# A change to a kernel

A Trainium2 kernel in Tile. Each change is traced through the code before it is run; then its result is given, and at the end why.

## The inputs

From the reference program:

~~~python
kernel_name = 'mk_xattn_ffn_d2_seqx_r4_1a9d7b'
~~~

The reference program's inputs, by name, type and shape:

~~~text
x: float32 [4, 512, 512]
ctx_1024: float32 [4, 512, 256]
L0_xattn_in_proj_w: float32 [512, 256]
L0_xattn_conv_w: float32 [512, 4]
L0_xattn_conv_b: float32 [512]
L0_xattn_x_proj_w: float32 [48, 512]
L0_xattn_dt_proj_w: float32 [512, 16]
L0_xattn_dt_proj_b: float32 [512]
L0_xattn_A_log: float32 [512, 16]
L0_xattn_D: float32 [512]
L0_ffn_gate_weight: float32 [64, 512]
L0_ffn_gate_up_proj: float32 [64, 384, 512]
L0_ffn_down_proj: float32 [64, 512, 192]
L0_ffn_similarity: float32 [64, 64]
L1_xattn_Wq: float32 [512, 2048]
L1_xattn_Wk: float32 [256, 2048]
L1_xattn_Wv: float32 [256, 2048]
L1_xattn_Wo: float32 [2048, 512]
L1_xattn_gq: float32 [128]
L1_xattn_gk: float32 [128]
L1_ffn_w1: float32 [2048, 512]
L1_ffn_w2: float32 [512, 2048]
~~~

## The kernel

This version passes the check below. Parts that the changes do not touch are left out, as marked.

~~~python
from contextlib import ExitStack
import concourse.bass as bass
import concourse.tile as tile
from concourse import mybir
from concourse._compat import with_exitstack
from concourse.masks import make_identity
F32 = mybir.dt.float32
F16 = mybir.dt.float16
BF16 = mybir.dt.bfloat16
I32 = mybir.dt.int32
U32 = mybir.dt.uint32
AF = mybir.ActivationFunctionType
ALU = mybir.AluOpType
AX = mybir.AxisListType
PSUM = bass.MemoryType.PSUM
DRAM = bass.MemoryType.DRAM
P = 128
B, S, DM = 4, 512, 512
NT = B * S // P
NC = DM // P
CTX = 256
EPS = 1e-5
DS, DC, DR = 16, 4, 16
NG = 4
E, TOPK, SEL, FI = 64, 8, 4, 192
THRESH = 0.5
FL = FI - P
FIRST, THREE = ((96, 4), (64, 16), (32, 42)), 42
ROOM = [2 * P + next((m for m, end in FIRST if i < end), 0) for i in range(E)]
BASE = [2 * i + min(i, THREE) for i in range(E + 1)]
ROWS = [sum(ROOM[:i]) for i in range(E + 1)]
NB = BASE[E]
NOV = (B * S * TOPK - (P + 1)) // P
RBITS = 14
# ... lines 35 to 40 stand in the diff
        nc = tc.nc
        self.tc, self.nc = tc, nc
        self.ident = pool.tile([P, P], F32, name="ident")
        make_identity(nc, self.ident)
        self.ones = pool.tile([P, P], F32, name="ones")
        nc.vector.memset(self.ones, 1.0)
def rsqrt(nc, pool, out, v, tag):
    shape = list(out.shape)
    r = pool.tile(shape, F32, name=f"rs_r_{tag}", tag=f"rs_r_{tag}")
    t = pool.tile(shape, F32, name=f"rs_t_{tag}", tag=f"rs_t_{tag}")
    nc.scalar.activation(t, v, AF.Sqrt)
    nc.vector.reciprocal(r, t)
    nc.vector.tensor_tensor(t, r, r, ALU.mult)
    nc.vector.tensor_tensor(t, t, v, ALU.mult)
    nc.vector.tensor_scalar(t, t, -0.5, 1.5, ALU.mult, ALU.add)
    nc.vector.tensor_tensor(out, r, t, ALU.mult)
def layernorm_stats(nc, pool, xs, tag):
    n = len(xs)
    mv = pool.tile([P, n, 2], F32, name=f"mv_{tag}", tag=f"mv_{tag}")
    for i, x in enumerate(xs):
        st = pool.tile([P, 6], F32, name=f"st_{tag}", tag=f"st_{tag}")
        nc.vector.bn_stats(st, x)
        nc.vector.bn_aggr(mv[:, i, :], st)
    ve = pool.tile([P, n], F32, name=f"ve_{tag}", tag=f"ve_{tag}")
    nc.vector.tensor_scalar(ve, mv[:, :, 1], EPS, None, ALU.add)
    rstd = pool.tile([P, n], F32, name=f"rstd_{tag}", tag=f"rstd_{tag}")
# ... lines 67 to 218 stand in the diff
def moe_phase(ctx, cm, x_all, w):
    tc, nc = cm.tc, cm.nc
    keep = ctx.enter_context(tc.tile_pool(name="b_keep", bufs=1))
    dp = ctx.enter_context(tc.tile_pool(name="b_dram", bufs=1, space=DRAM))
    xn_dram = dp.tile([B * S, DM], F32, name="xn_dram")
    y_dram = dp.tile([ROWS[E], DM], F32, name="y_dram")
    z_dram = dp.tile([NOV * P, DM], F32, name="z_dram")
    r = dict(wk=keep.tile([P, NT, TOPK], F32, name="wk"),
             pos=keep.tile([P, NT, TOPK], I32, name="pos"),
             tok=keep.tile([P, NB], I32, name="tok"),
             widx=keep.tile([P, E], I32, name="widx"),
             idxf=keep.tile([P, NT, TOPK], F32, name="idxf"),
             wo=keep.tile([P, NT, TOPK], F32, name="wo"),
             inner=keep.tile([P, NT, TOPK], F32, name="inner"),
             over=keep.tile([P, NT, TOPK], F32, name="over"),
             nov=keep.tile([E, 1], F32, name="nov"),
             room=keep.tile([E, 1], F32, name="room"),
             many=keep.tile([1, 1], I32, name="many"))
    route(cm, x_all, w, xn_dram, r)
    experts(cm, w, xn_dram, y_dram, r["tok"], r["widx"])
    many = nc.values_load(r["many"][0:1, 0:1], min_val=0, max_val=NOV)
    with tc.If(many > 0):
        rest(cm, x_all, w, xn_dram, z_dram, r, many)
    wk, pos = r["wk"], r["pos"]
    combine(cm, x_all, y_dram, wk, pos)
@with_exitstack
def combine(ctx, cm, x_all, y_dram, wk, pos):
    tc, nc = cm.tc, cm.nc
    gp = ctx.enter_context(tc.tile_pool(name="b_comb", bufs=8))
    for t in range(NT):
        for k in range(TOPK):
            yg = gather(nc, gp, "yg", DM, y_dram[:, :], pos[:, t, k:k + 1])
            nc.vector.scalar_tensor_tensor(x_all[:, t, :], yg, wk[:, t, k:k + 1],
                                           x_all[:, t, :], ALU.mult, ALU.add)
@with_exitstack
def route(ctx, cm, x_all, w, xn_dram, r):
    tc, nc = cm.tc, cm.nc
    wk, pos, tok, idxf = (r[n] for n in ("wk", "pos", "tok", "idxf"))
    cp = ctx.enter_context(tc.tile_pool(name="r_const", bufs=1))
    p2 = ctx.enter_context(tc.tile_pool(name="r_p2", bufs=2))
    p4 = ctx.enter_context(tc.tile_pool(name="r_p4", bufs=4))
    ps = ctx.enter_context(tc.tile_pool(name="r_ps", bufs=2, space=PSUM))
    p1 = ctx.enter_context(tc.tile_pool(name="r_p1", bufs=1, space=PSUM))
# ... lines 262 to 266 left out
    def iota(shape, name, pattern, base=0, mult=0):
        t = cp.tile(shape, I32, name=f"{name}_i")
        gp.iota(t, pattern=pattern, base=base, channel_multiplier=mult)
        return t
    def as_float(t, name, dtype=F32):
        f = cp.tile(list(t.shape), dtype, name=name)
# ... lines 273 to 279 left out
    before = cp.tile([P, P], F32, name="before")
    gp.affine_select(out=before, in_=cm.ones, pattern=[[1, P]], compare_op=ALU.is_gt, fill=0.0,
# ... lines 282 to 284 left out
    mv, rstd = layernorm_stats(nc, cp, [x_all[:, t, :] for t in range(NT)], "b")
    top = cp.tile([P, NT, TOPK], F32, name="top")
    idx = cp.tile([P, NT, TOPK], U32, name="idx")
    for t in range(NT):
        xn = p2.tile([P, DM], F32, name="xn")
        vec.tensor_scalar(xn, x_all[:, t, :], mv[:, t, 0:1], rstd[:, t:t + 1],
                          ALU.subtract, ALU.mult)
        nc.sync.dma_start(xn_dram[t * P:(t + 1) * P, :], xn)
        pt = ps.tile([P, NC, P], F32, name="pt")
        for c in range(NC):
            nc.tensor.transpose(pt[:, c, :], xn[:, c * P:(c + 1) * P], cm.ident)
        xT = p2.tile([P, NC, P], F32, name="xT")
        nc.scalar.copy(xT, pt)
        pl = ps.tile([P, E], F32, name="pl")
        for c in range(NC):
            nc.tensor.matmul(pl, xT[:, c, :], gwT[:, c, :], start=c == 0, stop=c == NC - 1)
        nmx = p4.tile([P, 1], F32, name="nmx")
        vec.tensor_reduce(nmx, pl, AX.X, ALU.max, negate=True)
        probs = p4.tile([P, E], F32, name="probs")
        tot = p4.tile([P, 1], F32, name="tot")
        nc.scalar.activation(probs, pl, AF.Exp, bias=nmx, accum_out=tot)
# ... lines 306 to 313 left out
    vec.tensor_tensor(wk, top, ssum.unsqueeze(2).to_broadcast([P, NT, TOPK]), ALU.mult)
    vec.tensor_copy(idxf, idx)
    def onehot(k, name="oh"):
        oh = p4.tile([P, NT, E], F32, name=name)
        vec.tensor_tensor(oh, idxf[:, :, k:k + 1].to_broadcast([P, NT, E]), bmid(iota_e, NT),
# ... lines 319 to 324 left out
    def small_psum(shape):
        return p1.tile(shape, F32, name="psmall", tag="psmall")
# ... lines 327 to 332 left out
    sums = []
    for name, k0, k1 in (("prim", 0, SEL), ("sec", SEL, TOPK)):
# ... lines 335 to 341 left out
        sums.append(over_tiles(cnt, f"sum_{name}"))
        if name == "prim":
            cnt_all = cnt
    prim_c = column(sums[0], cm.ones[:, 0:1], "prim_c", E)
    sec_c = column(sums[1], cm.ones[:, 0:1], "sec_c", E)
    prow = small_psum([E, E])
    nc.tensor.matmul(prow, cm.ones[:, 0:E], sums[0], start=True, stop=True)
# ... lines 349 to 352 left out
    vec.tensor_scalar(pm, pm, 1.0, 3e38, ALU.subtract, ALU.mult)
# ... lines 354 to 395 left out
    at = cp.tile([E, E], F32, name="at")
# ... lines 397 to 400 left out
    nc.tensor.matmul(pperm, lanes, at, start=True, stop=True)
    rows = cp.tile([P, E], F32, name="rows")
# ... lines 403 to 428 left out
    row = cp.tile([P, NT, E], F32, name="row")
# ... lines 430 to 439 left out
    shape = [P, NT, TOPK]
# ... lines 441 to 486 left out
class Expert:
    def __init__(self, cm, wp, sp, ps, pg, w, xn_dram):
        self.cm, self.nc = cm, cm.nc
        self.wp, self.sp, self.ps, self.pg = wp, sp, ps, pg
# ... lines 491 to 501 left out
    def turn_x(self, s):
        nc = self.nc
        s["xT"] = self.sp.tile([P, NC, 3 * P], F32, name="xT")
        for j, n in enumerate(s["n"]):
            pt = self.ps.tile([P, NC, P], F32, name="pt")
# ... lines 507 to 511 left out
    def gate_up(self, s):
        nc, n = self.nc, sum(s["n"])
        pgs = []
        for m in range(3):
            pg = self.pg.tile([P, 3 * P], F32, name="pg")
# ... lines 517 to 523 left out
        nc.scalar.activation(sg[FL:, 1, 0:n], pgs[1][0:FL, 0:n], AF.Silu)
        nc.vector.tensor_tensor(h[FL:, 1, 0:n], sg[FL:, 1, 0:n], pgs[1][FL:, 0:n], ALU.mult)
        nc.vector.tensor_tensor(h[:, 0, 0:n], sg[:, 0, 0:n], pgs[2][:, 0:n], ALU.mult)
    def down(self, s, outs):
        nc = self.nc
        for j, (n, out) in enumerate(zip(s["n"], outs)):
            po = self.ps.tile([P, DM], F32, name="po")
            rows = slice(j * P, j * P + n)
            nc.tensor.matmul(po[0:n, :], s["h"][:, 0, rows], s["wd"][:, 0, :], start=True,
                             stop=False)
            nc.tensor.matmul(po[0:n, :], s["h"][FL:, 1, rows], s["wd"][FL:, 1, :], start=False,
                             stop=True)
            yo = self.sp.tile([P, DM], F32, name="yo")
            (nc.scalar.copy if j == 1 else nc.vector.tensor_copy)(yo[0:n, :], po[0:n, :])
            nc.sync.dma_start(out, yo[0:n, :])
@with_exitstack
def experts(ctx, cm, w, xn_dram, y_dram, tok, widx):
    tc, nc = cm.tc, cm.nc
    wp = ctx.enter_context(tc.tile_pool(name="e_w", bufs=4))
    sp = ctx.enter_context(tc.tile_pool(name="e_s", bufs=2))
    ps = ctx.enter_context(tc.tile_pool(name="e_ps", bufs=2, space=PSUM))
    pg = ctx.enter_context(tc.tile_pool(name="e_pg", bufs=4, space=PSUM))
    ex = Expert(cm, wp, sp, ps, pg, w, xn_dram)
    st = {}
    def blocks(i):
        return [(BASE[i] + j, min(P, ROOM[i] - j * P)) for j in range(BASE[i + 1] - BASE[i])]
    def rows(i):
        ends = list(range(ROWS[i], ROWS[i + 1], P)) + [ROWS[i + 1]]
        return zip(ends, ends[1:])
    for i in range(E + 2):
        if i < E:
            st[i] = ex.load(widx[:, i:i + 1], [tok[0:n, j:j + 1] for j, n in blocks(i)])
            ex.turn_x(st[i])
        if 1 <= i <= E:
            ex.gate_up(st[i - 1])
        if i >= 2:
            ex.down(st.pop(i - 2), [y_dram[r0:r1, :] for r0, r1 in rows(i - 2)])
@with_exitstack
def rest(ctx, cm, x_all, w, xn_dram, z_dram, r, many):
    tc, nc = cm.tc, cm.nc
    vec, gp = nc.vector, nc.gpsimd
    cp = ctx.enter_context(tc.tile_pool(name="o_const", bufs=1))
    p2 = ctx.enter_context(tc.tile_pool(name="o_p2", bufs=2))
    shape = [P, NT, TOPK]
    def iota(shape, name, pattern, mult=0, dtype=F32):
        t = cp.tile(shape, I32, name=f"o_{name}_i")
        gp.iota(t, pattern=pattern, base=0, channel_multiplier=mult)
        f = cp.tile(shape, dtype, name=f"o_{name}")
# ... lines 572 to 581 left out
    with tc.tile_pool(name="o_ps", bufs=1, space=PSUM) as ps:
        ends = []
        for name, op in (("before", ALU.is_gt), ("upto", ALU.is_ge)):
            m = cp.tile([E, E], F32, name=f"o_{name}")
            gp.affine_select(out=m, in_=cm.ones[0:E, 0:E], pattern=[[1, E]], compare_op=op,
                             fill=0.0, base=0, channel_multiplier=-1)
            pp = ps.tile([E, 1], F32, name=f"o_p{name}", tag="o_small")
# ... lines 589 to 591 left out
            ends.append(e)
        shift = cp.tile([E, 1], F32, name="o_shift")
        vec.tensor_scalar(shift, ends[0], float(P), r["room"], ALU.mult, ALU.subtract)
        diag = cp.tile([E, E], F32, name="o_diag")
        vec.tensor_scalar(diag, cm.ident[0:E, 0:E], shift, None, ALU.mult)
        pd = ps.tile([P, E], F32, name="o_pd", tag="o_small")
        nc.tensor.matmul(pd, cm.ones[0:E, :], diag, start=True, stop=True)
        shifts = cp.tile([P, E], F32, name="o_shifts")
        vec.tensor_copy(shifts, pd)
        row = cp.tile(shape, F32, name="o_row")
        for k in range(TOPK):
            oh = p2.tile([P, NT, E], F32, name="o_oh")
            vec.tensor_tensor(oh, r["idxf"][:, :, k:k + 1].to_broadcast([P, NT, E]),
                              bmid(iota_e, NT), ALU.is_equal)
            vec.tensor_tensor(oh, oh, bmid(shifts, NT), ALU.mult)
            vec.tensor_reduce(row[:, :, k:k + 1], oh, AX.X, ALU.add)
        vec.tensor_tensor(row, row, r["inner"], ALU.add)
        vec.tensor_scalar(row, row, float(1 << 15), None, ALU.add)
        vec.tensor_tensor(row, row, r["over"], ALU.mult)
        vec.tensor_scalar(row, row, float(1 << 15), None, ALU.subtract)
        rowz = cp.tile(shape, F32, name="o_rowz")
        vec.tensor_scalar(rowz, row, 0.0, None, ALU.max)
        pos = cp.tile(shape, I32, name="o_pos")
        vec.tensor_copy(pos, rowz)
        rowi = cp.tile(shape, I32, name="o_rowi")
        vec.tensor_copy(rowi, row)
        parts = []
        for name, op, by in (("blk", ALU.arith_shift_right, 7), ("lin", ALU.bitwise_and, P - 1)):
            ti = cp.tile(shape, I32, name=f"o_{name}_i")
            vec.tensor_scalar(ti, rowi, by, None, op)
            f = cp.tile(shape, F32, name=f"o_{name}")
            vec.tensor_copy(f, ti)
            parts.append(f)
        ptok = ps.tile([P, NOV], F32, name="o_ptok")
        for t in range(NT):
            for k in range(TOPK):
                ob = p2.tile([P, NOV], F16, name="o_ob")
                vec.tensor_scalar(ob, iota_b16, parts[0][:, t, k:k + 1], None, ALU.is_equal)
                ol = p2.tile([P, P], F16, name="o_ol")
                vec.tensor_scalar(ol, iota_p16, parts[1][:, t, k:k + 1], tokf[:, t:t + 1],
# ... lines 632 to 635 left out
        done = cp.tile([E, NOV], F32, name="o_done")
        vec.tensor_scalar(done, iota_b[0:E, :], ends[1], None, ALU.is_ge)
        pe = ps.tile([P, NOV], F32, name="o_pe")
        nc.tensor.matmul(pe, cm.ones[0:E, :], done, start=True, stop=True)
        rows = cp.tile([P, NOV], F32, name="o_rows")
        vec.tensor_scalar(rows, pe, float(E - 1), None, ALU.min)
        vec.tensor_scalar(rows, rows, float(P), lane, ALU.mult, ALU.add)
        vec.tensor_copy(widx, rows)
    zero = cp.tile([P, DM], F32, name="o_zero")
    vec.memset(zero, 0.0)
    for j in range(NOV):
        nc.sync.dma_start(z_dram[j * P:(j + 1) * P, :], zero)
    wp = ctx.enter_context(tc.tile_pool(name="o_w", bufs=1))
    ps = ctx.enter_context(tc.tile_pool(name="o_eps", bufs=1, space=PSUM))
    pg = ctx.enter_context(tc.tile_pool(name="o_pg", bufs=3, space=PSUM))
    ex = Expert(cm, wp, wp, ps, pg, w, xn_dram)
    with tc.For_i(0, many, 1) as i:
        at = wp.tile([P, 2], I32, name="o_at")
        vec.tensor_copy(at[:, 0:1], tok[:, bass.ds(i, 1)])
        vec.tensor_copy(at[:, 1:2], widx[:, bass.ds(i, 1)])
        s = ex.load(at[:, 1:2], [at[:, 0:1]])
        ex.turn_x(s)
        ex.gate_up(s)
# ... lines 659 to 665 stand in the diff
    p2 = ctx.enter_context(tc.tile_pool(name="c_p2", bufs=2))
    p3 = ctx.enter_context(tc.tile_pool(name="c_p3", bufs=3))
    small = ctx.enter_context(tc.tile_pool(name="c_small", bufs=4))
    pmm = ctx.enter_context(tc.tile_pool(name="c_pmm", bufs=2, space=PSUM))
    psc = ctx.enter_context(tc.tile_pool(name="c_psc", bufs=2, space=PSUM))
    ptr = ctx.enter_context(tc.tile_pool(name="c_ptr", bufs=2, space=PSUM))
# ... lines 672 to 677 stand in the diff
    gkq = cp.tile([HD, 1], F32, name="gkq")
    nc.vector.tensor_scalar(gkq, gains[:, 0:1], gains[:, 1:2], HD ** -0.5, ALU.mult, ALU.mult)
    mv, rstd = layernorm_stats(nc, cp, [x_all[:, t, :] for t in range(NT)], "c")
    xnT = cp.tile([P, NC, B * S], F32, name="xnT")
    for t in range(NT):
        xn = p2.tile([P, DM], F32, name="xn", tag="kn")
        nc.vector.tensor_scalar(xn, x_all[:, t, :], mv[:, t, 0:1], rstd[:, t:t + 1],
                                ALU.subtract, ALU.mult)
        pt = ptr.tile([P, NC, P], F32, name="pt")
        for c in range(NC):
            nc.tensor.transpose(pt[:, c, :], xn[:, c * P:(c + 1) * P], cm.ident)
        nc.scalar.copy(xnT[:, :, t * P:(t + 1) * P], pt)
    def keys_values(b, wt):
# ... lines 691 to 697 stand in the diff
                                 stop=c == KC - 1)
            kn = p2.tile([P, HG, HD], F32, name="kn")
            nc.scalar.copy(kn.rearrange("p h d -> p (h d)"), pk)
            sq = p2.tile([P, HG, HD], F32, name="ksq", tag="sq")
            nc.gpsimd.tensor_tensor(sq, kn, kn, ALU.mult)
            ms = small.tile([P, HG], F32, name="kms")
            nc.vector.tensor_reduce(ms, sq, AX.X, ALU.add)
            nc.vector.tensor_scalar(ms, ms, 1.0 / HD, EPS, ALU.mult, ALU.add)
            rk = small.tile([P, HG], F32, name="rk")
            rsqrt(nc, small, rk, ms, "k")
            nc.vector.tensor_tensor(kn, kn, rk.unsqueeze(2).to_broadcast([P, HG, HD]), ALU.mult)
            pt = ptr.tile([P, HG, P], F32, name="pkt", tag="pt")
            for h in range(HG):
                nc.tensor.transpose(pt[:, h, :], kn[:, h, :], cm.ident)
            nc.vector.tensor_scalar(kT[:, :, kc * P:(kc + 1) * P], pt, gkq, None, ALU.mult)
            pv = pmm.tile([P, W4], F32, name="pv", tag="pmm")
            for c in range(KC):
                nc.tensor.matmul(pv, ctxT[:, c, b, at], wt["Wv"][:, c, :], start=c == 0,
                                 stop=c == KC - 1)
            nc.scalar.copy(v[:, kc, :], pv)
        return kT, v
    def queries(b, h, wt):
        pq = pmm.tile([HD, S], F32, name="pq", tag="pmm")
        for c in range(NC):
            nc.tensor.matmul(pq, wt["Wq"][:, c, h * HD:(h + 1) * HD],
                             xnT[:, c, b * S:(b + 1) * S], start=c == 0, stop=c == NC - 1)
        qT = p2.tile([HD, S], F32, name="qT")
        nc.scalar.copy(qT, pq)
        sq = p2.tile([HD, S], F32, name="qsq", tag="sq")
        nc.gpsimd.tensor_tensor(sq, qT, qT, ALU.mult)
        pss = pav.tile([P, S // P], F32, name="pss")
        for i in range(S // P):
            nc.tensor.matmul(pss[:, i:i + 1], sq[:, i * P:(i + 1) * P], cm.ones[:, 0:1],
                             start=True, stop=True)
        ms = small.tile([P, S // P], F32, name="qms")
        nc.vector.tensor_scalar(ms, pss, 1.0 / HD, EPS, ALU.mult, ALU.add)
        rq = small.tile([P, S // P], F32, name="rq")
        rsqrt(nc, small, rq, ms, "q")
        return qT, rq
    def scores(kT, h, qT, rq, i):
        pscore = psc.tile([P, S], F32, name="psc")
        nc.tensor.matmul(pscore, qT[:, i * P:(i + 1) * P], kT[:, h, :], start=True, stop=True)
        mx = small.tile([P, 1], F32, name="mx")
        nc.vector.tensor_reduce(mx, pscore, AX.X, ALU.max, negate=True)
        nc.vector.tensor_tensor(mx, mx, rq[:, i:i + 1], ALU.mult)
        e = p3.tile([P, S], F32, name="e")
        tot = small.tile([P, 1], F32, name="tot")
        nc.scalar.activation(e, pscore, AF.Exp, bias=mx, scale=rq[:, i:i + 1], accum_out=tot)
# ... lines 746 to 748 left out
    def turn(e, eT, i):
        pt = ptr.tile([P, S // P, P], F32, name="pet", tag="pt")
        for kc in range(S // P):
            nc.tensor.transpose(pt[:, kc, :], e[:, kc * P:(kc + 1) * P], cm.ident)
        (nc.vector.tensor_copy if i % 2 else nc.scalar.copy)(eT[:, :, i * P:(i + 1) * P], pt)
    def values(eT, v, h, oT):
        po = pav.tile([HD, S], F32, name="po")
        for kc in range(S // P):
            nc.tensor.matmul(po, v[:, kc, h * HD:(h + 1) * HD], eT[:, kc, :], start=kc == 0,
                             stop=kc == S // P - 1)
        nc.scalar.copy(oT[:, h, :], po)
    def project(b, oT, wt):
        for i in range(S // P):
            px = pmm.tile([P, DM], F32, name="px", tag="pmm")
            for h in range(HG):
                nc.tensor.matmul(px, oT[:, h, i * P:(i + 1) * P], wt["Wo"][:, h, :],
                                 start=h == 0, stop=h == HG - 1)
            xv = x_all[:, b * NC + i, :]
            nc.vector.tensor_tensor(xv, xv, px, ALU.add)
    def load(g):
        cols = slice(g * W4, (g + 1) * W4)
        wt = {}
        for n, kk, pool in (("Wk", KC, p1), ("Wv", KC, p1), ("Wq", NC, p2)):
            wt[n] = pool.tile([P, kk, W4], F32, name=n)
            nc.sync.dma_start(wt[n], w[n][:, cols].rearrange("(c p) e -> p c e", p=P))
        wt["Wo"] = p1.tile([P, HG, DM], F32, name="Wo")
        nc.sync.dma_start(wt["Wo"], w["Wo"][cols, :].rearrange("(h p) e -> p h e", p=P))
        return wt
    tail = None
    for g in range(H // HG):
        wt = load(g)
        for b in range(B):
            kT, v = keys_values(b, wt)
            oT = p2.tile([HD, HG, S], F32, name="oT")
            for h in range(HG):
                qT, rq = queries(b, h, wt)
                eT = p2.tile([P, S // P, S], F32, name="eT")
# ... lines 786 to 788 left out
                for i in range(S // P):
                    if i + 1 < S // P:
                        es.append(scores(kT, h, qT, rq, i + 1))
                    turn(es[i], eT, i)
                def tail(eT=eT, v=v, h=h, oT=oT, b=b, wt=wt):
                    values(eT, v, h, oT)
                    if h == HG - 1:
                        project(b, oT, wt)
    tail()
def quantize(nc, pool, out, x, scale, lo, hi, name, on_act=False):
    t = pool.tile(list(x.shape), F32, name=f"q_{name}")
    nc.vector.tensor_scalar(t, x, scale, hi, ALU.mult, ALU.min)
    nc.vector.tensor_scalar(t, t, lo, MAGIC, ALU.max, ALU.add)
    if on_act:
        nc.scalar.activation(out, t, AF.Copy, bias=-MAGIC)
# ... lines 804 to 806 left out
def ffn_phase(ctx, cm, x_all, out, w):
    tc, nc = cm.tc, cm.nc
    cp = ctx.enter_context(tc.tile_pool(name="d_const", bufs=1))
    psum = ctx.enter_context(tc.tile_pool(name="d_ps", bufs=2, space=PSUM))
    ptr = ctx.enter_context(tc.tile_pool(name="d_ptr", bufs=1, space=PSUM))
    NH = DH // P
    w1 = cp.tile([P, NC, DH], BF16, name="w1")
    w2 = cp.tile([P, NH, DM], BF16, name="w2")
    wmean = []
    with tc.tile_pool(name="d_load", bufs=1) as lp, tc.tile_pool(name="d_q", bufs=2) as qp:
        srcs = []
        for n, kk in (("w1T", NC), ("w2T", NH)):
# ... lines 819 to 821 left out
            srcs.append(t)
        for t, dst, n in zip(srcs, (w1, w2), ("1", "2")):
# ... lines 824 to 830 left out
            nc.tensor.matmul(pm, cm.ones, one, start=True, stop=True)
            m = cp.tile([P, 1], F32, name=f"wmean{n}")
            nc.vector.tensor_scalar(m, pm, 1.0 / (DM * DH), EPS, ALU.mult, ALU.max)
            wmean.append(m)
# ... lines 835 to 839 left out
    p2 = ctx.enter_context(tc.tile_pool(name="d_p2", bufs=2))
    small = ctx.enter_context(tc.tile_pool(name="d_small", bufs=4))
    identb = cp.tile([P, P], BF16, name="identb")
    nc.vector.tensor_copy(identb, cm.ident)
    mv, rstd = layernorm_stats(nc, cp, [x_all[:, t, :] for t in range(NT)], "d")
    def scales(x, wm, name):
        mx = small.tile([P, 1], F32, name=f"mx{name}")
        nc.vector.tensor_reduce(mx, x, AX.X, ALU.max, apply_absolute_value=True)
        nc.vector.tensor_scalar(mx, mx, EPS, None, ALU.max)
        sc = small.tile([P, 1], F32, name=f"sc{name}")
        nc.vector.reciprocal(sc, mx)
        nc.vector.tensor_scalar(sc, sc, 127.0, None, ALU.mult)
        de = small.tile([P, 1], F32, name=f"de{name}")
        nc.vector.tensor_scalar(de, mx, 1.0 / 127.0, wm, ALU.mult, ALU.mult)
        return sc, de
    def turn(q, n, name):
        qT = p2.tile([P, n, P], BF16, name=f"T{name}")
        for s in range(0, n, 8):
            m = min(8, n - s)
            pt = ptr.tile([P, m, P], BF16, name=f"pt{name}{s}")
            for c in range(m):
                nc.tensor.transpose(pt[:, c, :], q[:, (s + c) * P:(s + c + 1) * P], identb)
            nc.vector.tensor_copy(qT[:, s:s + m, :], pt)
        return qT
    def first(t):
        xn = p2.tile([P, DM], F32, name="xn")
        nc.vector.tensor_scalar(xn, x_all[:, t, :], mv[:, t, 0:1], rstd[:, t:t + 1],
                                ALU.subtract, ALU.mult)
        sc, de = scales(xn, wmean[0], "a")
        xq = p2.tile([P, DM], BF16, name="xq")
        quantize(nc, p2, xq, xn, sc, -128.0, 127.0, "x")
        xT = turn(xq, NC, "x")
        hid = p2.tile([P, DH], F32, name="hid")
        for n in range(DH // 512):
            ph = psum.tile([P, 512], F32, name="ph")
            for c in range(NC):
                nc.tensor.matmul(ph, xT[:, c, :], w1[:, c, n * 512:(n + 1) * 512],
                                 start=c == 0, stop=c == NC - 1)
            nc.scalar.activation(hid[:, n * 512:(n + 1) * 512], ph, AF.Gelu, scale=de)
        return hid
    def second(t, hid):
        sc, de = scales(hid, wmean[1], "b")
        hq = p2.tile([P, DH], BF16, name="hq")
        quantize(nc, p2, hq, hid, sc, -128.0, 127.0, "h")
        hT = turn(hq, NH, "h")
        po = psum.tile([P, DM], F32, name="po")
        for c in range(NH):
            nc.tensor.matmul(po, hT[:, c, :], w2[:, c, :], start=c == 0, stop=c == NH - 1)
        y = p2.tile([P, DM], F32, name="y")
        nc.vector.scalar_tensor_tensor(y, po, de, x_all[:, t, :], ALU.mult, ALU.add)
        nc.sync.dma_start(out[t * P:(t + 1) * P, :], y)
    hid = first(0)
    for t in range(NT):
        now = hid
        if t + 1 < NT:
            hid = first(t + 1)
        second(t, now)
@with_exitstack
def whole(ctx, tc, io):
# ... lines 899 to 916 stand in the diff
    import concourse.bacc as bacc
    from concourse.bass_utils import run_bass_kernel_spmd
    def get(name):
        return np.asarray(inputs[name])
    def per_part(name):
        return get(name).reshape(-1, P).T
    a, f, c, d = "L0_xattn_", "L0_ffn_", "L1_xattn_", "L1_ffn_"
    cols = np.r_[0:FI, FI + P:2 * FI, FI:FI + P]
    down = get(f + "down_proj").transpose(0, 2, 1)
    arrays = {
        "x": get("x").reshape(B * S, DM),
# ... lines 928 to 937 stand in the diff
        "gate_up": get(f + "gate_up_proj")[:, cols, :].reshape(E, 2 * FI, NC, P)
        .transpose(0, 3, 2, 1).reshape(E * P, NC * 2 * FI),
        "down": np.stack([down[:, 0:P], np.concatenate([down[:, P:]] * 2, axis=1)], axis=2)
        .reshape(E * P, 2 * DM),
        "similarity": get(f + "similarity"),
        "Wq": get(c + "Wq"),
        "Wk": get(c + "Wk"),
        "Wv": get(c + "Wv"),
        "Wo": get(c + "Wo"),
        "gq": get(c + "gq").reshape(HD, 1),
        "gk": get(c + "gk").reshape(HD, 1),
        "w1T": get(d + "w1").T,
        "w2T": get(d + "w2").T,
    }
    arrays = {n: np.ascontiguousarray(v) for n, v in arrays.items()}
    nc = bacc.Bacc("TRN2", target_bir_lowering=False, num_devices=1)
    io = {n: nc.dram_tensor(n, v.shape, mybir.dt.from_np(v.dtype), kind="ExternalInput").ap()
          for n, v in arrays.items()}
    io["out"] = nc.dram_tensor("out", (B * S, DM), F32, kind="ExternalOutput").ap()
    with tile.TileContext(nc) as tc:
        whole(tc, io)
    r = run_bass_kernel_spmd(nc, [arrays], core_ids=[0])
    return r.results[0]["out"].reshape(B, S, DM)
~~~

## The check

Each version is built for the chip and then run in the instruction-level simulator with its race detector on. The run must end, and the outputs must be finite and agree with the reference within bounds. A version can fail by a data race, a semaphore race, a deadlock, NaN or inf, wrong values, a read of memory that it has not written, or a refusal by the build. The simulator fills memory that was never written with NaN and refuses most reads of bytes that still belong to an earlier tile. Tile gives a tile its slot at its first write; tiles of one tag take their slots in the order in which the code first writes them, while other ready work may be reordered; a deadlock over slots is found when the kernel is built. The race detector takes semaphore waits and drains, with what follows from them, as order. Queue order serves between TensorE's matmuls and transposes, except in the row-tile case below; on another engine it does not order a compute instruction's write after an earlier compute instruction's read, whatever the distance. It also counts as data races, when nothing orders them, two engines on one PSUM bank and 32-partition quadrant, reads included; two matmuls from different row tiles of one tiling mode into one bank and quadrant; and two Pool instructions in which different Q7 cores both read or both write the same 16 partitions, the cores being counted from each operand's start partition. A wait on an engine's compute instruction covers its earlier compute instructions. Most reads of SBUF or PSUM bytes last written under another tensor's name are refused, padding included.

## Change 1, to the kernel above

~~~diff
--- before.py
+++ after.py
@@ -35,6 +35,7 @@
 H, HD = 16, 128
 HG = 4
 DH = 2048
+RESET = 1e30
 MAGIC = 12582912.0
 class Common:
     def __init__(self, tc, pool):
@@ -67,152 +68,298 @@
     rsqrt(nc, pool, rstd, ve, tag)
     return mv, rstd
 @with_exitstack
-def ssm_phase(ctx, cm, x_all, ctxT, w):
+def ssm_phase(ctx, cm, x_all, w):
     tc, nc = cm.tc, cm.nc
+    pool = {n: ctx.enter_context(tc.tile_pool(name=f"a_p{n}", bufs=n)) for n in (1, 2, 3, 4, 5, 6)}
     cp = ctx.enter_context(tc.tile_pool(name="a_const", bufs=1))
-    p1 = ctx.enter_context(tc.tile_pool(name="a_p1", bufs=1))
-    p2 = ctx.enter_context(tc.tile_pool(name="a_p2", bufs=2))
-    p3 = ctx.enter_context(tc.tile_pool(name="a_p3", bufs=3))
-    p4 = ctx.enter_context(tc.tile_pool(name="a_p4", bufs=4))
-    p5 = ctx.enter_context(tc.tile_pool(name="a_p5", bufs=5))
-    p6 = ctx.enter_context(tc.tile_pool(name="a_p6", bufs=6))
     small = ctx.enter_context(tc.tile_pool(name="a_small", bufs=2))
     dp = ctx.enter_context(tc.tile_pool(name="a_dram", bufs=1, space=DRAM))
-    ps = ctx.enter_context(tc.tile_pool(name="a_ps", bufs=2, space=PSUM))
+    ps = ctx.enter_context(tc.tile_pool(name="a_ps", bufs=1, space=PSUM))
     py = ctx.enter_context(tc.tile_pool(name="a_py", bufs=2, space=PSUM))
-    pda = ctx.enter_context(tc.tile_pool(name="a_pda", bufs=4, space=PSUM))
+    pda = ctx.enter_context(tc.tile_pool(name="a_pda", bufs=2, space=PSUM))
     KC = CTX // P
-    wcv = cp.tile([P, KC, DC, DM], F32, name="wcv")
-    winT = p4.tile([P, KC, DM], F32, name="winT", tag="bb")
-    nc.scalar.dma_start(winT, w["in_proj_wT"].rearrange("(k p) e -> p k e", p=P))
-    cw = p4.tile([P, DC, DM], F32, name="cw", tag="cb")
-    nc.scalar.dma_start(cw, w["conv_wT"].unsqueeze(0).to_broadcast([P, DC, DM]))
-    for k in range(KC):
-        nc.vector.tensor_tensor(wcv[:, k], winT[:, k:k + 1, :].to_broadcast([P, DC, DM]), cw,
-                                ALU.mult)
+    NP = DS // 2
+    R = 64
+    def load_x(b):
+        nc.sync.dma_start(x_all[:, b * NC:(b + 1) * NC, :],
+                          w["x"][b * S:(b + 1) * S, :].rearrange("(c p) d -> p c d", p=P))
+    winT = pool[4].tile([P, KC, DM], F32, name="winT", tag="bb")
+    nc.sync.dma_start(winT, w["in_proj_wT"].rearrange("(k p) e -> p k e", p=P))
     vecs = {}
-    for n in ("conv_b", "dt_proj_b", "D"):
-        t = vecs[n] = cp.tile([P, NC], F32, name=f"v_{n}")
+    for n, shape in (("conv_w", [P, NC, DC]), ("conv_b", [P, NC]), ("D", [P, NC])):
+        t = vecs[n] = cp.tile(shape, F32, name=f"v_{n}")
         nc.scalar.dma_start(t, w[n])
     negA = cp.tile([P, NC, DS], F32, name="negA")
     nc.scalar.dma_start(negA, w["A_log"].rearrange("(c p) n -> p c n", p=P))
-    xpT = cp.tile([P, NC, DR + 2 * DS], F32, name="xpT")
-    nc.scalar.dma_start(xpT, w["x_proj_wT"].rearrange("(c p) k -> p c k", p=P))
-    dtT = cp.tile([DR, DM], F32, name="dtT")
-    nc.scalar.dma_start(dtT, w["dt_proj_wT"])
+    xpT = cp.tile([P, NC, R], F32, name="xpT")
+    nc.vector.memset(xpT[:, :, DR:R // 2], 0.0)
+    for at, rows_ in ((slice(0, DR), slice(0, DR)), (slice(R // 2, R), slice(DR, DR + 2 * DS))):
+        nc.scalar.dma_start(xpT[:, :, at],
+                            w["x_proj_wT"][:, rows_].rearrange("(c p) k -> p c k", p=P))
+    dtT = cp.tile([DR + 1, DM], F32, name="dtT")
+    nc.scalar.dma_start(dtT[0:DR, :], w["dt_proj_wT"])
+    nc.scalar.dma_start(dtT[DR:, :], w["dt_proj_b"])
     nc.scalar.activation(negA, negA, AF.Exp)
-    nc.vector.tensor_scalar(negA, negA, -1.0, None, ALU.mult)
-    bc_dram = dp.tile([B, 2 * DS, S], F32, name="bc_dram")
+    nc.vector.tensor_scalar(negA, negA, -1.0, -1e-27, ALU.mult, ALU.min)
+    half = cp.tile([P, NC], F32, name="half")
+    nc.vector.memset(half, -0.5)
+    bc_dram = dp.tile([B, R // 2, S], F32, name="bc_dram")
+    wcv_dram = dp.tile([P, KC, DC, DM], F32, name="wcv_dram")
     st = {}
+    def load_ctx(b):
+        t = pool[2].tile([P, KC, S + DC - 1], F32, name="ctxb")
+        nc.vector.memset(t[:, :, 0:DC - 1], 0.0)
+        nc.sync.dma_start(t[:, :, DC - 1:],
+                          w["ctxT"][:, b * S:(b + 1) * S].rearrange("(k p) s -> p k s", p=P))
+        st[b] = dict(ctx=t, w=[], u=[], gz=[], delta=[], du=[], bb=[], cb=[],
+                     mv=small.tile([P, NC, 2], F32, name="mv"))
+    def load_wcv(b, c):
+        t = pool[2].tile([P, KC, DC, P], F32, name="wcvc")
+        nc.sync.dma_start(t, wcv_dram[:, :, :, c * P:(c + 1) * P])
+        st[b]["w"].append(t)
+    def conv(b, c, parts):
+        s = st[b]
+        if 0 in parts:
+            s["pin"] = ps.tile([P, S], F32, name="pin")
+        for i in parts:
+            k, j = divmod(i, DC)
+            nc.tensor.matmul(s["pin"], s["w"][c][:, k, j, :], s["ctx"][:, k, j:j + S], start=i == 0,
+                             stop=i == KC * DC - 1)
+    def take_conv(b, c):
+        u = pool[6].tile([P, S], F32, name="u")
+        nc.scalar.activation(u, st[b]["pin"], AF.Identity, bias=vecs["conv_b"][:, c:c + 1])
+        st[b]["u"].append(u)
+    def conv_0(c):
+        s = st[0]
+        pin = (ps if c % 2 else py).tile([P, S], F32, name="pin0", tag="pa" if c % 2 else "yT")
+        for k in range(KC):
+            nc.tensor.matmul(pin, winT[:, k, c * P:(c + 1) * P], s["ctx"][:, k, DC - 1:],
+                             start=k == 0, stop=k == KC - 1)
+        xin = pool[2].tile([P, S + DC - 1], F32, name="xin", tag="wcvc")
+        nc.gpsimd.memset(xin[:, 0:DC - 1], 0.0)
+        nc.scalar.copy(xin[:, DC - 1:], pin)
+        u = pool[6].tile([P, S], F32, name="u")
+        nc.vector.tensor_scalar(u, xin[:, DC - 1:], vecs["conv_w"][:, c, DC - 1:],
+                                vecs["conv_b"][:, c:c + 1], ALU.mult, ALU.add)
+        for j in range(DC - 1):
+            nc.vector.scalar_tensor_tensor(u, xin[:, j:j + S], vecs["conv_w"][:, c, j:j + 1], u,
+                                           ALU.mult, ALU.add)
+        nc.scalar.activation(u, u, AF.Silu)
+        s["u"].append(u)
+    def fold():
+        cw = pool[4].tile([P, DC, DM], F32, name="cw", tag="cb")
+        nc.sync.dma_start(cw, w["conv_wT"].unsqueeze(0).to_broadcast([P, DC, DM]))
+        for k, tag in enumerate(("bb", "cb")):
+            t = pool[4].tile([P, DC, DM], F32, name=f"wcv{k}", tag=tag)
+            nc.gpsimd.tensor_tensor(t, winT[:, k:k + 1, :].to_broadcast([P, DC, DM]), cw,
+                                    ALU.mult)
+            nc.sync.dma_start(wcv_dram[:, k], t)
+    def silu_u(b):
+        for u in st[b]["u"]:
+            nc.scalar.activation(u, u, AF.Silu)
+    def stats(b, c):
+        sts = small.tile([P, 6], F32, name="st_a")
+        nc.vector.bn_stats(sts, x_all[:, b * NC + c, :])
+        nc.vector.bn_aggr(st[b]["mv"][:, c, :], sts)
+    def norm(b):
+        s = st[b]
+        ve = small.tile([P, NC], F32, name="ve_a")
+        nc.gpsimd.tensor_scalar(ve, s["mv"][:, :, 1], EPS, None, ALU.add)
+        s["rstd"] = small.tile([P, NC], F32, name="rstd_a")
+        nc.gpsimd.tensor_tensor(s["rstd"], ve, half, ALU.pow)
+        s["nmr"] = small.tile([P, NC], F32, name="nmr")
+        nc.gpsimd.tensor_tensor(s["nmr"], s["mv"][:, :, 0], s["rstd"], ALU.mult)
+        nc.gpsimd.tensor_scalar(s["nmr"], s["nmr"], -1.0, None, ALU.mult)
+    def silu_gz(b):
+        s = st[b]
+        for c in range(NC):
+            gz = pool[5].tile([P, S], F32, name="gz")
+            nc.scalar.activation(gz, x_all[:, b * NC + c, :], AF.Silu, bias=s["nmr"][:, c:c + 1],
+                                 scale=s["rstd"][:, c:c + 1])
+            s["gz"].append(gz)
     def project(b):
-        xs = [x_all[:, b * NC + c, :] for c in range(NC)]
-        mv, rstd = layernorm_stats(nc, small, xs, "a")
-        nmr = small.tile([P, NC], F32, name="nmr")
-        nc.vector.tensor_tensor(nmr, mv[:, :, 0], rstd, ALU.mult)
-        nc.vector.tensor_scalar(nmr, nmr, -1.0, None, ALU.mult)
-        us, gzs = [], []
+        pd = st[b]["pd"] = ps.tile([R, S], F32, name="pd", tag="pa")
         for c in range(NC):
-            pin = ps.tile([P, S], F32, name="pin", tag="pa")
-            i = 0
-            for k in range(KC):
-                for j in range(DC):
-                    nc.tensor.matmul(pin, wcv[:, k, j, c * P:(c + 1) * P],
-                                     ctxT[:, k, b, j:j + S], start=i == 0,
-                                     stop=i == KC * DC - 1)
-                    i += 1
-            u = p6.tile([P, S], F32, name="u")
-            nc.scalar.activation(u, pin, AF.Silu, bias=vecs["conv_b"][:, c:c + 1])
-            us.append(u)
-        for c in range(NC):
-            gz = p6.tile([P, S], F32, name="gz")
-            nc.scalar.activation(gz, xs[c], AF.Silu, bias=nmr[:, c:c + 1], scale=rstd[:, c:c + 1])
-            gzs.append(gz)
-        pd = ps.tile([DR + 2 * DS, S], F32, name="pd", tag="pa")
-        for c in range(NC):
-            nc.tensor.matmul(pd, xpT[:, c, :], us[c], start=c == 0, stop=c == NC - 1)
-        xd = p1.tile([DR + 2 * DS, S], F32, name="xd")
-        nc.scalar.copy(xd, pd)
-        nc.sync.dma_start(bc_dram[b], xd[DR:, :])
-        st[b] = dict(u=us, gz=gzs, xd=xd, delta=[], du=[])
-    def steps(b, c):
+            nc.tensor.matmul(pd, xpT[:, c, :], st[b]["u"][c], start=c == 0, stop=c == NC - 1)
+    def take_project(b):
+        xd = st[b]["xd"] = pool[1].tile([R, S], F32, name="xd")
+        nc.scalar.activation(xd, st[b]["pd"], AF.Identity, bias=cm.ident[0:R, DR:DR + 1])
+        nc.sync.dma_start(bc_dram[b], xd[R // 2:, :])
+    def rows(b, g):
+        for name, row in (("bb", g * NG), ("cb", DS + g * NG)):
+            t = pool[4].tile([P, NG, S], F32, name=name, tag=name)
+            nc.sync.dma_start(
+                t, bc_dram[b, row:row + NG, :].unsqueeze(0).to_broadcast([P, NG, S]))
+            st[b][name].append(t)
+    def steps_a(b, c):
         s = st[b]
-        pdt = ps.tile([P, S], F32, name="pdt", tag="pa")
-        nc.tensor.matmul(pdt, dtT[:, c * P:(c + 1) * P], s["xd"][0:DR, :], start=True, stop=True)
-        bias = vecs["dt_proj_b"][:, c:c + 1]
-        delta = p5.tile([P, S], F32, name="delta")
-        ln = p1.tile([P, S], F32, name="ln")
-        wt = p1.tile([P, S], F32, name="wt")
-        nc.scalar.activation(delta, pdt, AF.Relu, bias=bias)
-        nc.scalar.activation(pdt, pdt, AF.Abs, bias=bias)
-        nc.scalar.activation(pdt, pdt, AF.Exp, scale=-1.0)
-        nc.vector.tensor_scalar(wt, pdt, 1.0, None, ALU.add)
-        nc.scalar.activation(ln, wt, AF.Ln)
-        nc.vector.scalar_tensor_tensor(pdt, wt, 1.0, pdt, ALU.subtract, ALU.subtract)
-        nc.vector.tensor_tensor(pdt, ln, pdt, ALU.subtract)
-        nc.vector.tensor_tensor(delta, delta, pdt, ALU.add)
-        du = p5.tile([P, S], F32, name="du")
+        pdt = s["pdt"] = ps.tile([P, S], F32, name="pdt", tag="pa")
+        nc.tensor.matmul(pdt, dtT[:, c * P:(c + 1) * P], s["xd"][0:DR + 1, :], start=True,
+                         stop=True)
+        e, wt = (pool[1].tile([P, S], F32, name=n) for n in ("e", "wt"))
+        s["e"], s["wt"] = e, wt
+        nc.scalar.activation(e, pdt, AF.Abs)
+        nc.scalar.activation(e, e, AF.Exp, scale=-1.0)
+        nc.scalar.activation(wt, e, AF.Identity, bias=cm.ones[:, 0:1])
+    def steps_ln(b):
+        s = st[b]
+        s["ln"] = (pool[1].tile([P, S], F32, name="ln") if b == 0 else
+                   ps.tile([P, S], F32, name="ln", tag="pin"))
+        nc.scalar.activation(s["ln"], s["wt"], AF.Ln)
+    def steps_b(b, c):
+        s = st[b]
+        e, wt, ln = s["e"], s["wt"], s["ln"]
+        nc.vector.scalar_tensor_tensor(e, wt, 1.0, e, ALU.subtract, ALU.subtract)
+        nc.vector.tensor_tensor(e, ln, e, ALU.subtract)
+        delta = pool[5].tile([P, S], F32, name="delta")
+        nc.vector.scalar_tensor_tensor(delta, s["pdt"], 0.0, e, ALU.max, ALU.add)
+        du = pool[5].tile([P, S], F32, name="du")
         nc.gpsimd.tensor_tensor(du, delta, s["u"][c], ALU.mult)
+        nc.gpsimd.memset(delta[:, 0:1], RESET)
         s["delta"].append(delta)
         s["du"].append(du)
-    def rows(b):
-        bbs, cbs = [], []
-        for g in range(DS // NG):
-            bb = p4.tile([P, NG, S], F32, name="bb", tag="bb")
-            cb = p4.tile([P, NG, S], F32, name="cb", tag="cb")
-            for t, row in ((bb, g * NG), (cb, DS + g * NG)):
-                nc.sync.dma_start(
-                    t, bc_dram[b, row:row + NG, :].unsqueeze(0).to_broadcast([P, NG, S]))
-            bbs.append(bb)
-            cbs.append(cb)
-        st[b].update(bb=bbs, cb=cbs)
-    def recur(b, c):
+    seq = [(b, c, i) for b in range(B) for c in range(NC) for i in range(NP)]
+    dBus, dAs, hcs, yTs = {}, {}, {}, {}
+    def inputs(q):
+        if q < len(seq):
+            b, c, i = seq[q]
+            j = i % 2 * 2
+            dBus[q] = pool[3].tile([P, 2, S], F32, name="dBu")
+            nc.gpsimd.tensor_tensor(dBus[q], st[b]["bb"][i // 2][:, j:j + 2, :],
+                                    st[b]["du"][c].unsqueeze(1).to_broadcast([P, 2, S]), ALU.mult)
+    def decays(q):
+        if q < len(seq):
+            b, c, i = seq[q]
+            dAs[q] = pda.tile([P, 2, S], F32, name="dA")
+            for j in range(2):
+                n = 2 * i + j
+                nc.scalar.activation(dAs[q][:, j, :], st[b]["delta"][c], AF.Exp,
+                                     scale=negA[:, c, n:n + 1])
+    def scan(q):
+        b, c, i = seq[q]
+        j = i % 2 * 2
+        cb = st[b]["cb"][i // 2][:, j:j + 2, :]
+        hc = hcs[q] = pool[4].tile([P, 2, S], F32, name="hc")
+        dA, dBu = dAs.pop(q), dBus.pop(q)
+        on_pool = i in (0, 2, 4)
+        h = hc if on_pool else dA
+        flat = [t.rearrange("p a s -> p (a s)") for t in (h, dA, dBu)]
+        nc.vector.tensor_tensor_scan(*flat, 0.0, ALU.mult, ALU.add)
+        (nc.gpsimd if on_pool else nc.vector).tensor_tensor(hc, h, cb, ALU.mult)
+    def turn_onto(yT, t, first, last):
+        for lc in range(NC):
+            nc.tensor.matmul(yT[:, lc, :], t[:, lc * P:(lc + 1) * P], cm.ident,
+                             is_transpose=True, start=first and lc == 0, stop=last,
+                             skip_group_check=True)
+    def sums(q):
+        if q < 0:
+            return
+        b, c, i = seq[q]
+        if i == 0:
+            yTs[b, c] = py.tile([P, NC, P], F32, name="yT")
+        hc = hcs.pop(q)
+        for j in range(2):
+            turn_onto(yTs[b, c], hc[:, j, :], i == 0 and j == 0, i == NP - 1 and j == 1)
+        if i == 4:
+            turn_onto(yTs[b, c], st[b]["Du"], False, False)
+    def direct(b, c):
+        st[b]["Du"] = pool[1].tile([P, S], F32, name="Du")
+        nc.scalar.activation(st[b]["Du"], st[b]["u"][c], AF.Copy, scale=vecs["D"][:, c:c + 1])
+    def gate(b, c):
         s = st[b]
-        u, gz, delta, du = (s[n][c] for n in ("u", "gz", "delta", "du"))
-        y = py.tile([P, S], F32, name="y")
-        for g in range(DS // NG):
-            bb, cb = s["bb"][g], s["cb"][g]
-            for j in range(NG):
-                n = g * NG + j
-                if j % 2 == 0:
-                    dBu = p3.tile([P, 2, S], F32, name="dBu")
-                    nc.gpsimd.tensor_tensor(dBu, bb[:, j:j + 2, :],
-                                            du.unsqueeze(1).to_broadcast([P, 2, S]), ALU.mult)
-                hc = p3.tile([P, S], F32, name="hc")
-                dA = pda.tile([P, S], F32, name="dA")
-                nc.scalar.activation(dA, delta, AF.Exp, scale=negA[:, c, n:n + 1])
-                if j + 1 < NG:
-                    nc.vector.tensor_tensor_scan(dA, dA, dBu[:, j % 2, :], 0.0, ALU.mult, ALU.add)
-                    nc.vector.tensor_tensor(hc, dA, cb[:, j, :], ALU.mult)
-                else:
-                    hs = p2.tile([P, S], F32, name="hs")
-                    nc.vector.tensor_tensor_scan(hs, dA, dBu[:, j % 2, :], 0.0, ALU.mult, ALU.add)
-                    nc.gpsimd.tensor_tensor(hc, hs, cb[:, j, :], ALU.mult)
-                nc.tensor.matmul(y, cm.ident, hc, start=n == 0, stop=n == DS - 1)
-        yg = p1.tile([P, S], F32, name="yg")
-        nc.vector.scalar_tensor_tensor(yg, u, vecs["D"][:, c:c + 1], y, ALU.mult, ALU.add)
-        nc.gpsimd.tensor_tensor(yg, yg, gz, ALU.mult)
-        pt = ps.tile([P, NC, P], F32, name="pt", tag="pa")
+        pg = ps.tile([P, NC, P], F32, name="pgz", tag="pa")
         for lc in range(NC):
-            nc.tensor.transpose(pt[:, lc, :], yg[:, lc * P:(lc + 1) * P], cm.ident)
+            nc.tensor.transpose(pg[:, lc, :], s["gz"][c][:, lc * P:(lc + 1) * P], cm.ident)
+        s["pgz"] = pg
+    def take_gate(b, c):
+        s = st[b]
+        s["gzT"] = pool[1].tile([P, NC, P], F32, name="gzT")
+        nc.scalar.copy(s["gzT"], s["pgz"])
+    def result(b, c):
+        t = pool[1].tile([P, NC, P], F32, name="yg")
+        nc.vector.tensor_tensor(t, yTs.pop((b, c)), st[b]["gzT"], ALU.mult)
         xv = x_all[:, b * NC:(b + 1) * NC, c * P:(c + 1) * P]
-        nc.vector.tensor_tensor(xv, xv, pt, ALU.add)
+        nc.gpsimd.tensor_tensor(xv, xv, t, ALU.add)
+    def ahead(b, s):
+        if s % 4 == 0 and 4 <= s <= 16:
+            take_conv(b, s // 4 - 1)
+        if s < 16:
+            conv(b, s // 4, (s % 4 * 2, s % 4 * 2 + 1))
+        if s in (4, 8):
+            load_wcv(b, s // 4 + 1)
+        if s == 17:
+            silu_u(b)
+            for c in range(NC):
+                stats(b, c)
+            norm(b)
+        if s == 18:
+            project(b)
+        if s == 19:
+            take_project(b)
+        if s in (22, 24, 26, 28):
+            steps_b(b, (s - 22) // 2)
+        if s in (20, 22, 24, 26):
+            steps_a(b, (s - 20) // 2)
+        if s in (21, 23, 25, 27):
+            steps_ln(b)
+        if s == 28:
+            silu_gz(b)
+        if s == 20 and b + 1 < B:
+            start(b + 1)
+        if s in (26, 28, 30, 31):
+            rows(b, (26, 28, 30, 31).index(s))
+    def start(b):
+        load_ctx(b)
+        load_wcv(b, 0)
+        load_wcv(b, 1)
+    load_ctx(0)
+    load_x(0)
+    for c in range(NC):
+        conv_0(c)
+    fold()
     project(0)
-    rows(0)
+    take_project(0)
+    for g in range(DS // NG):
+        rows(0, g)
+    for b in range(1, B):
+        load_x(b)
     for c in range(NC):
-        steps(0, c)
-    for b in range(B):
-        for c in range(NC):
-            recur(b, c)
-            if b + 1 < B:
-                if c == 1:
-                    project(b + 1)
-                elif c == 2:
-                    steps(b + 1, 0)
-                    steps(b + 1, 1)
-                elif c == 3:
-                    rows(b + 1)
-                    steps(b + 1, 2)
-                    steps(b + 1, 3)
+        stats(0, c)
+    norm(0)
+    steps_a(0, 0)
+    steps_ln(0)
+    steps_b(0, 0)
+    decays(0)
+    inputs(0)
+    inputs(1)
+    start(1)
+    SL = NC * NP
+    for q, (b, c, i) in enumerate(seq):
+        inputs(q + 2)
+        decays(q + 1)
+        if i == 2 and q > 2:
+            result(*seq[q - 3][:2])
+        scan(q)
+        if i == 3:
+            direct(b, c)
+        if q == 0:
+            silu_gz(0)
+        if q in (4, 6, 13):
+            steps_b(0, len(st[0]["du"]))
+        if q in (2, 4, 11):
+            steps_a(0, len(st[0]["du"]))
+        if q in (3, 5, 12):
+            steps_ln(0)
+        late = 6 if c == NC - 1 or q < NP else 1
+        if i == late + 1:
+            take_gate(b, c)
+        if b + 1 < B:
+            ahead(b + 1, q % SL)
+        if i == late:
+            gate(b, c)
+        sums(q - 1)
+    sums(len(seq) - 1)
+    result(B - 1, NC - 1)
 def bmid(ap, n):
     return ap.unsqueeze(1).to_broadcast([ap.shape[0], n, ap.shape[1]])
 @with_exitstack
@@ -659,7 +806,7 @@
         ex.down(s, [z_dram[bass.ds(i * P, P), :]])
     combine(cm, x_all, z_dram, r["wo"], pos)
 @with_exitstack
-def attn_phase(ctx, cm, x_all, ctxT, w):
+def attn_phase(ctx, cm, x_all, w):
     tc, nc = cm.tc, cm.nc
     cp = ctx.enter_context(tc.tile_pool(name="c_const", bufs=1))
     p1 = ctx.enter_context(tc.tile_pool(name="c_p1", bufs=1))
@@ -672,6 +819,9 @@
     pav = ctx.enter_context(tc.tile_pool(name="c_pav", bufs=1, space=PSUM))
     W4 = HG * HD
     KC = CTX // P
+    ctxT = cp.tile([P, KC, B, S], F32, name="ctxT")
+    nc.sync.dma_start(ctxT.rearrange("p k b s -> p k (b s)"),
+                      w["ctxT"].rearrange("(k p) s -> p k s", p=P))
     gains = cp.tile([HD, 2], F32, name="gains")
     nc.sync.dma_start(gains[:, 0:1], w["gq"])
     nc.sync.dma_start(gains[:, 1:2], w["gk"])
@@ -691,7 +841,7 @@
         kT = p2.tile([HD, HG, S], F32, name="kT")
         v = p2.tile([P, S // P, W4], F32, name="v")
         for kc in range(S // P):
-            at = slice(DC - 1 + kc * P, DC - 1 + (kc + 1) * P)
+            at = slice(kc * P, (kc + 1) * P)
             pk = pmm.tile([P, W4], F32, name="pk", tag="pmm")
             for c in range(KC):
                 nc.tensor.matmul(pk, ctxT[:, c, b, at], wt["Wk"][:, c, :], start=c == 0,
@@ -899,18 +1049,11 @@
     nc = tc.nc
     keep = ctx.enter_context(tc.tile_pool(name="keep", bufs=1))
     x_all = keep.tile([P, NT, DM], F32, name="x_all")
-    ctxT = keep.tile([P, CTX // P, B, S + DC - 1], F32, name="ctxT")
-    nc.vector.memset(ctxT[:, :, :, 0:DC - 1], 0.0)
-    for b in range(B):
-        cols = slice(b * S, (b + 1) * S)
-        nc.sync.dma_start(x_all[:, b * NC:(b + 1) * NC, :],
-                          io["x"][cols, :].rearrange("(c p) d -> p c d", p=P))
-        for k in range(CTX // P):
-            nc.sync.dma_start(ctxT[:, k, b, DC - 1:], io["ctxT"][k * P:(k + 1) * P, cols])
     cm = Common(tc, keep)
-    ssm_phase(cm, x_all, ctxT, io)
+    with tc.manual_schedule():
+        ssm_phase(cm, x_all, io)
     moe_phase(cm, x_all, io)
-    attn_phase(cm, x_all, ctxT, io)
+    attn_phase(cm, x_all, io)
     ffn_phase(cm, x_all, io["out"], io)
 def kernel(**inputs):
     import numpy as np
@@ -928,10 +1071,11 @@
         "ctxT": get("ctx_1024").reshape(B * S, CTX).T,
         "in_proj_wT": get(a + "in_proj_w").T,
         "conv_wT": get(a + "conv_w").T,
+        "conv_w": get(a + "conv_w").reshape(NC, P, DC).transpose(1, 0, 2),
         "conv_b": per_part(a + "conv_b"),
         "x_proj_wT": get(a + "x_proj_w").T,
         "dt_proj_wT": get(a + "dt_proj_w").T,
-        "dt_proj_b": per_part(a + "dt_proj_b"),
+        "dt_proj_b": get(a + "dt_proj_b").reshape(1, DM),
         "A_log": get(a + "A_log"),
         "D": per_part(a + "D"),
         "gate_wT": get(f + "gate_weight").T,
~~~

### Trace

1. Hunks in order.
 - `RESET = 1e30` is new.
 - `ssm_phase` is rewritten. SBUF pools are 1 to 6 deep. PSUM is `ps` bufs 1 (tags `pin`, `pa`), `py` bufs 2 (tag `yT`) and `pda` bufs 2 of `[P, 2, S]`. `wcv_dram` and a 32-row `bc_dram` are in DRAM, and a 128-trip schedule drives everything.
 - `attn_phase` loads its own `ctxT`, and `at` loses the offset `DC - 1`.
 - `whole` drops the shared `ctxT` and the x loads, and wraps the ssm phase in `tc.manual_schedule()`.
 - Host: `conv_w` is added, and `dt_proj_b` becomes `[1, DM]`.

2. PSUM room. `pin` 1 bank, `pa` 1, `yT` 2, and `dA` is 2*512*4 = 4096 B = 2 banks times 2 slots = 4. The sum is 8 of 8. `ln` for b > 0 takes tag `pin`, and `pin0` takes tags `pa` and `yT`, so neither adds a bank.

3. SBUF room, per partition. Kept: `x_all` 32 KiB, ident and ones 1. Pool 1: seven tiles of 2 KiB (xd, e, wt, ln, Du, gzT, yg) = 14. Pool 2: ctxb about 8.1, wcvc 8. Pool 3: 12. Pool 4: bb 32, cb 32, hc 16. Pool 5: gz, delta, du 30. Pool 6: 12. Constants about 3.6, small under 1. The sum is about 202 KiB against about 208. It fits, and the margin is over 5 KiB.

4. Could the single `pa` slot be claimed while held? In program order before the loop: `pin0` c=1 and c=3, `pd`, then `pdt` of `steps_a(0, 0)`, read last in `steps_b(0, 0)`. In the loop: q=2 pdt(1), q=4 steps_b(1) and then steps_a(2), q=6 steps_b(2) and then pgz(0,0), copied out at q=7. Then q=9 pgz, q=10 copy, q=11 pdt(3), q=13 steps_b(3), q=17 pgz, q=18 `take_gate` and then `project`, q=19 `take_project`. From s=20 to 28 pdt tiles follow each other with `steps_b` printed before `steps_a`. s=30 is pgz and s=31 its copy. In later batches pgz(b,0) is at s=1, copied at s=2. Every claim follows the last reader of the holder.

5. The `pin` slot: conv parts run s=0..15, and `take_conv` at s=4, 8, 12, 16 precedes the next `conv` in `ahead`. `ln` of b > 0 is written at 21, 23, 25, 27 and last read at 22, 24, 26, 28. During batch 0's own steps at q=3, 5, 12 the slot belongs to conv, but `if b == 0` puts that `ln` in SBUF. No overlap results.

6. The recurrence pipeline. At q the code creates dBu q+2, with q and q+1 live: 3 slots of 3. `decays(q + 1)` makes dA q+1 beside q: 2 of 2, and q-1 was finished in `scan(q - 1)`. hc is read by `sums` one trip later, 4 slots. yT(b,c+1) is created at its i=1 trip, and yT(b,c) is read by `result` at i=2, so 2 slots serve.

7. Rows. The last reader of cb(b,0) is scan 25 and the refill is at s=26; cb(b,1) scan 27, refill 28; cb(b,2) scan 29, refill 30; cb(b,3) scan 31, refill 31, after `scan(q)` in that trip. bb is read two trips sooner. The first use of the new bb[0] is `inputs(32)` at q=30, after s=26. At startup bb order is winT, wcv0, bb0, bb1, bb2, bb3; bb2 reuses winT, whose last reader is `fold`. cb runs the same way.

8. Other slots.
 - u: 6 slots. At s=4, 8 the free slots serve; at s=12 and 16, u(b,0) and u(b,1) are past `direct` (q=3, 11).
 - delta: 5 slots. The fourth new one at s=28 needs delta(b,2), last read by `decays(23)` at q=22.
 - gz: 4 new at s=28, with only gz(b,3) live of 5.
 - wcvc: c=2 is loaded at s=4 after c=0's last matmul at s=3, c=3 at s=8, and the next batch at s=20.
 - gzT: `result` at i=2 comes before `take_gate`.
 - Du: written at i=3, read when `sums` handles i=4.
 A slot cycle under printed order is not found.

9. Does one scan over two states leak the first into the second? `flat` joins 1024 elements. `delta[:, 0:1]` is set to 1e30 and `negA` is capped by `-1e-27`, so the exponent at element 0 and 512 is at most -1000 and exp gives 0. h there equals dBu, as with initial 0. `du` is computed from the true delta before the memset; both are on Pool, where queue order alone does not order the write after the read. Tile tracks that WAR pair on the tile and gives it a semaphore.

10. Transposed accumulation. `start=first and lc == 0` clears the whole bank's bits, then lc=1..3 overwrite clear columns, and j=1 onward finds bits set and adds. The Trainium skill (PSUM page) limits "never accumulates" to 1- and 2-byte transposes and says an fp32 one sets its bits, and these are fp32. yT[l, lc, p] = y[p, lc*P+l], and pgz has the same index form, so the product equals the old transpose of yg. D*u enters through `Du` once per (b,c), at i=4.

11. Bias row. xpT columns 16..31 are zeroed by memset, 0..15 and 32..63 by DMA (rows 16..47). pd row 16 is 0, and the bias `cm.ident[0:R, DR:DR + 1]` adds 1 at partition 16. `xd[0:17]` with `dtT[16] = dt_proj_b` gives the bias. `xd[R // 2:]` holds the 32 B and C rows. Softplus: max(pdt,0) + ln(wt) - ((wt-1)-e), as before.

12. Convolutions. `conv_0` has three zero columns, taps j=0..2 on `xin[:, j:j + S]`, tap 3 with the bias, then Silu. Host `conv_w` gives [p, c, j] for channel c*P+p. Later batches apply Identity plus bias and Silu in place at s=17, before `project` at 18. `wcv_dram` is fully written, k=0 and 1, before the first `load_wcv`.

13. Operand legality. Vector instructions here have at most one PSUM tensor input: scan reads dA with dBu in SBUF, `steps_b` reads ln or pdt with e, `result` reads yT with gzT. Pool touches only SBUF: for i in 0, 2, 4 h is `hc`. Pool operands all start at partition 0, so Q7 cores stay on their own partitions. `ALU.pow` on Pool with -0.5 replaces `rsqrt`; the variance plus EPS is positive, so values are finite. Whether Pool's `tensor_tensor` accepts pow, the Trainium skill does not say.

14. x_all order. stats and gz of batch b+1 (s=17, 28) precede any `result` of that batch. `result(b, 3)` runs at the next batch's i=2 or after the loop. Attention: `ctxT` is filled by one DMA of `[P, 2, 2048]`, and `at = kc*P` matches the missing pad. Its 16 KiB replaces the kept tensor.

15. Weighing. No certain fault was met. The riskiest new access is the in-place two-bank scan with a shared carry, closed by the `RESET` memset and the `-1e-27` cap. What remains open is Pool's pow and the builder's handling of manual order. The forecast is a pass.

Verdict before the run: it passes the check (chance of passing: 83 in 100).

### Result

The version passed the check. It also gave the right result on a Trainium2 chip.

## Why change 1 passed

A near version deadlocked:

~~~text
DeadlockException: Deadlock detected!
Tile pdt_518 (needed by I-519, InstMatmult from kernel.py::197) is waiting for a slot of tag 'pa' of pool 'a_ps' (bufs=1); all of that tag's slots are held by pgz_493.
If the tiles on a line above must be live at the same time, raise bufs= for their tag or give some of them another tag.
  line 1101, in kernel: with tile.TileContext(nc) as tc:
~~~

From that version to this one:

~~~diff
--- before.py
+++ after.py
@@ -315,7 +315,7 @@
     load_ctx(0)
     load_x(0)
-    fold()
     for c in range(NC):
         conv_0(c)
+    fold()
     project(0)
     take_project(0)
@@ -345,9 +345,9 @@
         if q == 0:
             silu_gz(0)
-        if q in (4, 6, 12):
+        if q in (4, 6, 13):
             steps_b(0, len(st[0]["du"]))
-        if q in (2, 4, 10):
+        if q in (2, 4, 11):
             steps_a(0, len(st[0]["du"]))
-        if q in (3, 5, 11):
+        if q in (3, 5, 12):
             steps_ln(0)
         late = 6 if c == NC - 1 or q < NP else 1
~~~

The tightest place is tag `pa` of `a_ps`, with one slot shared by `pin0` (c=1 and c=3), `pd`, `pdt` and `pgz`. For c=1 of batch 0, `late` is 1, so `gate` writes `pgz` at q=9 and its only reader, `nc.scalar.copy(s["gzT"], s["pgz"])`, is issued at q=10.

In the loop body `steps_a` stands before `take_gate`. The near version's `if q in (2, 4, 10):` therefore issues the fourth `pdt` matmul at q=10 ahead of the copy that frees the slot. Under `tc.manual_schedule()` the printed order stands on each engine, and on ACT the copy stands behind the `Abs` of `steps_a`, which reads the new `pdt`, so the claim waits on a release behind it. The message says this: `pdt_518` waits for `'pa'`, held by `pgz_493`. It does not name the trip; the code gives q=10, the only `pdt` claim of the near version that meets an uncopied `pgz`. The other difference, the place of `fold()`, claims slots of tags `bb` and `cb` only, none of `pa`.

`if q in (2, 4, 11):` puts the claim one trip after the copy. `steps_ln` moves to 12 and `steps_b` to 13, since `steps_b` stands before `steps_ln` within a trip. `pdt` is then last read at q=13, before `gate` claims the slot at q=17. The fourth `du` is first needed by `inputs(24)` at q=22.

The deciding rule, a first write waits for the release of the tile that holds its slot, comes from the stated check and the message.

The trace in hindsight. The forecast was right. Step 4 decided it: it asks whether the single `pa` slot is claimed while held and lists "q=9 pgz, q=10 copy, q=11 pdt(3), q=13 steps_b(3)". Recounted from `late`, the loop order and the q tuples, these hold, as do the later trips s=17 to 31 and s=1, 2. The other slot, bank and space counts also recount correctly: 8 banks, delta at s=28, `cb` refills, about 202 KiB. The result settles the two doubts left open in steps 13 and 15: Pool accepts `ALU.pow`, and the builder takes this manual order. The chip run also agreed.

To carry over. When a hand-ordered software pipeline shares a one-slot PSUM tag between tiles of different stages, list every claim and the last read of the previous holder by trip and by position within the trip. A claim in the same trip as the release but printed before it deadlocks if the release depends on the claim or stands on its engine behind something that does, as the copy of `pgz` stands on ACT behind the `Abs` of `pdt` here.
